# A change to a kernel

A Trainium2 kernel in raw Bass. Each change is traced through the code before it is run; then its result is given, and at the end why.

## The inputs

From the reference program:

~~~python
kernel_name = 'mk_vit_tower_d1_tok_img768_r4_e944db'
~~~

The reference program's inputs, by name, type and shape:

~~~text
x: float32 [64, 4, 96, 96]
L0_tok_ln1_g: float32 [4096]
L0_tok_ln1_b: float32 [4096]
L0_tok_W_proj: float32 [4096, 192]
L0_tok_b_proj: float32 [192]
L0_tok_ln2_g: float32 [192]
L0_tok_ln2_b: float32 [192]
L0_attn_theta: float32 [96]
L0_attn_W_combine: float32 [192, 96]
L0_ffn_router_w: float32 [8, 192]
L0_ffn_Wg: float32 [8, 768, 192]
L0_ffn_Wu: float32 [8, 768, 192]
L0_ffn_Wd: float32 [8, 192, 768]
~~~

## The kernel

This version passes the check below. Parts that the changes do not touch are left out, as marked.

~~~python
import math
from contextlib import ExitStack
import concourse.bass as bass
from concourse import mybir
def vit_tower(nc, x, ln1_g, ln1_b, w_proj, b_proj, ln2_g, ln2_b, theta, w_comb, router,
              w_exp, out, slot_x):
    f32 = mybir.dt.float32
    f16 = mybir.dt.float16
    bf16 = mybir.dt.bfloat16
    i32 = mybir.dt.int32
    u32 = mybir.dt.uint32
    ALU = mybir.AluOpType
    ACT = mybir.ActivationFunctionType
    AX = mybir.AxisListType.X
    TILES, P, KT, TOKX = x.shape
    TOK = TOKX - 1
    ONE_Q = TOK // 32 * 32
    D = w_proj.shape[1]
    D2 = D - P
    KD = KT * P
    SEQ = 9
    IMGS = TOK // SEQ
    SPARE = 128
    NTOK = out.shape[0] - SPARE
    LAST = NTOK - (TILES - 1) * TOK
# ... lines 26 to 29 left out
    HA = HEADS // HB
# ... lines 31 to 33 left out
    E, _, EW = w_exp.shape
    HID = 768
    W2 = 2 * HID
    BLK = 256
    STEPS = HID // BLK
    HT = BLK // P
    CHUNK = P
    MORE = (2 * NTOK - 1) // CHUNK
    CHUNKS = E + MORE
    ROW = D + (P - D2) + 2
    NP = 8
# ... lines 45 to 47 left out
    GROUPS = [(0, 2), (2, 4), (4, 5)]
    EPS = 1e-5
    BIG = 512.0
    MAGIC = 1.5 * 2.0 ** 23
# ... lines 52 to 54 left out
    RSQRT_SEED = float(0x5F1FFFF9)
    RSQRT_FIRST = 0.703952253
    RSQRT_BACK = (2.38924456, 3.0 / RSQRT_FIRST ** 2)
    RSQRT_GAIN = 0.5 * (1 + 3.2e-7) * RSQRT_FIRST ** 3
# ... lines 59 to 71 stand in the diff
        return splits_of(n, on_pool(n))
    def spread(ap, dim, n):
        shape = list(ap.shape)
        shape[dim] = n
        return ap.broadcast_to(shape)
    ctx = ExitStack()
    with ctx:
        def sb(name, shape, dt=f32):
            return ctx.enter_context(nc.sbuf_tensor(name, shape, dt))
        def sem(name):
            return ctx.enter_context(nc.semaphore(name))
# ... lines 83 to 91 left out
        GS = 4
# ... lines 93 to 97 left out
        def carve(size, dt=f32):
            nonlocal at
            at += size
            assert at <= E * EW
            return flat[:, at - size:at].bitcast(dt)
        diff = carve(P, i32)
        part = carve(TOK, i32)
# ... lines 105 to 111 stand in the diff
        home_i = carve(E, i32)
        away_i = carve(E, i32)
# ... lines 114 to 118 left out
        share = sb("share", [P, 1])
# ... lines 120 to 123 left out
        before = sb("before", [P, P], bf16)
        mask = sb("mask", [P, 2, TOK], f16)
        c_iota = sb("c_iota", [P, MORE, E])
        home = sb("home", [P, E])
        away = sb("away", [P, E])
        pow8 = sb("pow8", [P, MORE])
        e_valid = sb("e_valid", [P, TILES, E])
        row_no = sb("row_no", [P, TILES])
# ... lines 132 to 175 left out
        xs = sb("xs", [P, TILES, 2, ROW])
# ... lines 177 to 180 left out
        gexp = sb("gexp", [P, TILES])
        wsel = sb("wsel", [P, 3, TILES])
        hot = sb("hot", [P, 2, TILES, E])
        either = sb("either", [P, TILES + 1, E], bf16)
        place = sb("place", [P, TILES + 1, E])
        val = sb("val", [P, TILES, E])
        slot_val = sb("slot_val", [P, TILES, E])
        full = sb("full", [P, E])
        HALF = E // 2
        cum = sb("cum", [P, 2, HALF + E])
        base = sb("base", [P, E])
        posm = sb("posm", [P, 2, TILES, E])
        posf = sb("posf", [P, 2, TILES])
        posi = sb("posi", [P, 2, TILES], u32)
        cmp = sb("cmp", [P, MORE, E])
        cexp = sb("cexp", [P, MORE])
        word = sb("word", [P, 1])
        wordi = sb("wordi", [P, 1], i32)
        wboth = sb("wboth", [P, 3, TILES, E])
        meta = sb("meta", [P, TILES, E, 3], f16)
# ... lines 201 to 208 left out
        xc = reuse_shared(4 * ROW).rearrange("p (j w) -> p j w", j=4)
        x1h = reuse_shared(2 * CHUNK, f16).rearrange("p (j k t) -> p j k t", j=2, k=2)
        x1l = reuse_shared(CHUNK, f16).rearrange("p (j t) -> p j t", j=2)
        act = reuse_shared(2 * BLK).rearrange("p (j n) -> p j n", j=2)
        hid = reuse_shared(2 * BLK).rearrange("p (j n) -> p j n", j=2)
        hh = reuse_shared(BLK, f16).rearrange("p (j h t) -> p j h t", j=2, h=HT)
        hl = reuse_shared(BLK, bf16).rearrange("p (j h t) -> p j h t", j=2, h=HT)
# ... lines 216 to 225 left out
        BANK = 512
        ps = ctx.enter_context(nc.psum_tensor("ps", [P, 8 * BANK], f32))
        def pcol(b, off, n, rows=P):
            return ps[0:rows, b * BANK + off:b * BANK + off + n]
# ... lines 230 to 241 left out
        def scratch(g, n, off=0):
# ... lines 243 to 254 left out
        blank_out = sem("blank_out")
        pool_consts = sem("pool_consts")
# ... lines 257 to 285 left out
        xs_ready = sem("xs_ready")
# ... lines 287 to 289 left out
        xnT_done = sem("xnT_done")
        xnT_ready = sem("xnT_ready")
# ... lines 292 to 305 stand in the diff
        xh_ready = sem("xh_ready")
        xcT_ready = sem("xcT_ready")
        gu_done = sem("gu_done")
# ... lines 309 to 317 stand in the diff
        vchain = sem("vchain")
        pchain = sem("pchain")
# ... lines 320 to 325 stand in the diff
            if j >= 1:
                eng.wait_ge(sq_used_vec if vec_ssq(t) else sq_used_pool, (NG - 1) * (t // 2) + j)
# ... lines 328 to 338 left out
        def wait_split(eng, n):
            for pool in (True, False):
# ... lines 341 to 347 stand in the diff
            to = 2 * e * EW + j * PW
            if e < ACT_EXPERTS:
                eng.wait_ge(hi_done, n + 1)
            else:
                eng.wait_ge(high_in[e - ACT_EXPERTS], 16)
                eng.wait_ge(stage_in[n % STAGES], 16 * (n // STAGES + 1))
            ops.tensor_tensor(lo_w[:, to + EW:to + EW + PW], stage[:, n % STAGES, :], hi_w[:, to:to + PW],
                              ALU.subtract).then_inc(split_pool if on_pool(n) else split_vec, 1)
        block = ctx.enter_context(nc.Block())
        @block.sync
        def _(sp):
            def load_x(t, q):
                ks = slice(q * KT // XQ, (q + 1) * KT // XQ)
                wait_tok(sp, t - 2, q)
                sp.wait_ge(sq_ready, squared(t - 2, (q + 1) * NG // XQ - 1))
                if t < 4:
                    sp.wait_ge(sq_ready, squared(1, (q + 1) * NG // XQ - 1))
                sp.dma_start(xbuf[:, t % 2, ks, :], x[t, :, ks, :]).then_inc(x_in[t % 2][q], 16)
            def load_w(j):
                ks = slice(j * KC, (j + 1) * KC)
                sp.dma_start(wraw[:, ks, :], wsrc[:, ks, :]).then_inc(w_in[j], 16)
            def load_pieces(n0, n1):
                for n in range(n0, n1):
                    e, j = divmod(n, NP)
                    k = n % STAGES
                    if n >= STAGES:
                        sp.wait_ge(split_pool if on_pool(n - STAGES) else split_vec, splits(n - STAGES))
                    sp.dma_start(stage[:, k, :], w_exp[e, :, j * PW:(j + 1) * PW]).then_inc(stage_in[k], 16)
            sp.dma_start(gcol[:, :], ln1_g).then_inc(gain_in, 16)
            sp.dma_start(bcol[:, :], ln1_b).then_inc(bias_in, 16)
            wsrc = w_proj.rearrange("(p k) d -> p k d", p=P)
            for j in range(NW):
                ks = slice(j * KC, (j + 1) * KC)
                load_w(j)
                for t in range(2):
                    sp.dma_start(xbuf[:, t, ks, :], x[t, :, ks, :]).then_inc(first_in[t][j], 16)
            for dst, src in ((theta_b, theta), (bproj_b, b_proj), (ln2g_b, ln2_g), (ln2b_b, ln2_b)):
                sp.dma_start(dst[:, :], spread(src.rearrange("(o n) -> o n", o=1), 0, P)).then_inc(consts_in, 16)
            sp.dma_start(wcomb[:, :], w_comb).then_inc(consts_in, 16)
            sp.dma_start(rt1[:, :], router[0:P, :]).then_inc(consts_in, 16)
            sp.dma_start(rt2[:, :], router[P:D, :]).then_inc(consts_in, 16)
# ... lines 389 to 402 left out
            load_pieces(9, 11)
            load_x(4, 1)
            load_x(4, 2)
            load_pieces(11, 13)
# ... lines 407 to 414 stand in the diff
            sp.dma_start(slots[:, :, ROW - 2:ROW - 1].bitcast(i32), spare_row[:, :].rearrange("p (c o) -> p c o", o=1),
                         allow_slow_non_contiguous=True).then_inc(blank_out, 16)
            load_pieces(22, 44)
            sp.wait_ge(xn_ready, len(GROUPS))
# ... lines 419 to 431 stand in the diff
        def _(pool):
            steps = [0]
            def link(ins):
                steps[0] += 1
                ins.then_inc(pchain, 1)
                pool.wait_ge(pchain, steps[0])
# ... lines 438 to 451 left out
            for b in range(HB):
                r = slice(32 * b, 32 * b + 32)
                link(g.iota(part[r, :], pattern=[[0, TOK]], base=0, channel_multiplier=1))
                link(g.iota(imgd[r, :, :], pattern=[[1, IMGS], [0, SEQ]], base=0, channel_multiplier=-1))
            g.iota(e1_i[:, :], pattern=[[1, E]], base=1, channel_multiplier=0)
            g.iota(c_iota_i[:, :, :], pattern=[[1, MORE], [0, E]], base=0, channel_multiplier=0)
# ... lines 458 to 464 stand in the diff
                for j in range(j0, j1):
                    pool.wait_ge(sq_ready, squared(t, j))
# ... lines 467 to 470 left out
            def rests(n0, n1):
                for n in range(n0, n1):
                    if on_pool(n):
                        take_rest(pool, g, n)
            def low_parts(gr):
# ... lines 476 to 478 left out
                g.tensor_tensor(parts[0:TOK, t0:t1, P + P:], xs[0:TOK, t0:t1, 0, 0:P], parts[0:TOK, t0:t1, 0:P],
                                ALU.subtract).then_inc(parts_ready, 1)
# ... lines 481 to 510 left out
            pool.wait_ge(blank_out, 48)
# ... lines 512 to 515 left out
            for t in range(TILES):
                for k in range(2):
                    g.iota(xs[:, t, k, ROW - 2:ROW - 1].bitcast(i32), pattern=[[0, 1]], base=t * TOK, channel_multiplier=1)
            rests(24, 30)
            low_parts(0)
            low_parts(1)
# ... lines 522 to 578 stand in the diff
                    rows = TOK if t < TILES - 1 else LAST
                    pool.indirect_dma_start(
                        out=slot_x, out_offset=bass.IndirectOffsetOnAxis(ap=posi[0:rows, k, t:t + 1], axis=0),
# ... lines 582 to 609 stand in the diff
        def _(sc):
            a = nc.scalar
            def squares(t, j0, j1):
                for j in range(j0, j1):
                    wait_x(sc, t, j)
                    if j == 0:
                        if t == 2:
                            sc.wait_ge(csum_ready, 1)
                        elif t > 2:
                            sc.wait_ge(ssq_done, 5 - t)
                    elif t < 2:
                        wait_added(sc, t, j - 1)
                    elif j > 2:
                        wait_added(sc, t, j - 2)
                    else:
                        wait_added(sc, j % 2 if t == 2 else t - 1, NG - 1 if t == 2 or j == 1 else NG - 2)
                    dst = ssq(t) if j == 0 else term(t, j)
                    a.activation(dst, xbuf[:, t % 2, j * GS:(j + 1) * GS, 0:TOK], ACT.Square).then_inc(sq_ready, 1)
            def high_parts(n0, n1):
                for n in range(n0, min(n1, ACT_EXPERTS * NP)):
                    e, j = divmod(n, NP)
                    to = 2 * e * EW + j * PW
                    if n == NP * 2:
                        sc.wait_ge(csum_ready, 1)
                    sc.wait_ge(stage_in[n % STAGES], 16 * (n // STAGES + 1))
                    a.copy(hi_w[:, to:to + PW], stage[:, n % STAGES, :]).then_inc(hi_done, 1)
            def cosine_of(gr):
                t0, t1 = GROUPS[gr]
                n = t1 - t0
                sc.wait_ge(angle_ready, gr + 2)
                a.activation(in_group(gr, n * Q, n * Q, TOK), in_group(gr, 0, n * Q, TOK), ACT.Sin,
                             bias=halfpi[0:TOK, 0:1], scale=-FULL_TURN).then_inc(cos_ready, 1)
            def repeat(gr, l):
                t0, t1 = GROUPS[gr]
                n = t1 - t0
                sc.wait_ge(halves_ready, 2 * gr + l + 1)
                if gr == 2 and l == 0:
                    sc.wait_ge(qT_done, 1)
# ... lines 648 to 667 left out
            def rows(g):
# ... lines 669 to 782 left out
            sc.wait_ge(gap_ready, 1)
            a.activation(gexp[0:TOK, :], gap[0:TOK, :], ACT.Exp).then_inc(gexp_ready, 1)
            table(6, ACT.Silu)
            def silu(n):
                sc.wait_ge(gu_done, n + 1)
                if n >= 2:
# ... lines 789 to 809 stand in the diff
            rows_high(0)
            both_choices(1)
            for n in range(NSTEP):
                c, r = divmod(n, STEPS)
# ... lines 814 to 825 left out
        def _(dve):
            v = nc.vector
            steps = [0]
            def link(ins):
                steps[0] += 1
                ins.then_inc(vchain, 1)
# ... lines 832 to 838 stand in the diff
                return steps[0]
            def rsqrt(t0, n, vv, w):
# ... lines 841 to 894 left out
            def square_adds(t, j0, j1):
                total = pcol(2, 0, GS * TOK).rearrange("p (k t) -> p k t", k=GS)
# ... lines 897 to 1013 left out
            def queries(g):
# ... lines 1015 to 1025 left out
                v.tensor_tensor(low, qs, high, ALU.subtract).then_inc(halves_ready, 1)
# ... lines 1027 to 1034 left out
            def normed(g0, g1):
# ... lines 1036 to 1042 left out
                normalize(g0, t0, t1, lambda t: xs[0:TOK, t, 0, 0:D], lambda t: h1[0:TOK, t, :]).then_inc(xn_ready, g1 - g0)
            def choose(g):
                t0, t1 = GROUPS[g]
                n = t1 - t0
                ts = slice(t0, t1)
                choice = in_group(g, 256, 2 * n, TOK).rearrange("p (t k) -> p t k", k=2)
                first = in_group(g, 256 + 2 * n, n * E, TOK).rearrange("p (t e) -> p t e", e=E)
# ... lines 1050 to 1055 left out
                    last = v.max_index(topi[0:TOK, t, :], top[0:TOK, t, :], logit[0:TOK, t, :])
                link(last)
                link(v.tensor_scalar(choice, topi[0:TOK, ts, 0:2], 1.0, None, ALU.add))
# ... lines 1059 to 1065 stand in the diff
            square_adds(3, 1, 4)
            queries(0)
            square_adds(3, 4, NG)
# ... lines 1069 to 1090 left out
            v.tensor_tensor(gap[0:TOK, :], top[0:TOK, :, 1], top[0:TOK, :, 0], ALU.subtract).then_inc(gap_ready, 1)
            def pick(c, val_c):
                if c >= PB:
                    dve.wait_ge(xcT_done, c - PB + 3)
                v.tensor_tensor(picks(c)[0:TOK], spread(slot1[0:TOK, :].rearrange("p (o c) -> p o c", o=1), 1, TILES),
                                spread(val_c, 2, CHUNK), ALU.is_equal).then_inc(picks_ready, 1)
            dve.wait_ge(ranks_done, 1)
            te = TILES * E
            ranks = pcol(6, 0, te).rearrange("p (t e) -> p t e", e=E)
            chosen = ps[0:TOK, 6 * BANK + te + E:6 * BANK + 2 * te + E].rearrange("p (t e) -> p t e", e=E)
# ... lines 1101 to 1121 stand in the diff
                v.tensor_tensor(x1l[:, c % 2, :], pcol(7, 0, CHUNK), x1h[:, c % 2, 0, :], ALU.subtract)
                v.tensor_tensor(x1h[D2:P, c % 2, 1, :], ps[D2:P, 7 * BANK + CHUNK:7 * BANK + 2 * CHUNK], x1h[D2:P, c % 2, 1, :],
                                ALU.subtract).then_inc(xcT_ready, 1)
            def slot_facts(c):
                dve.wait_ge(xcT_done, c + 3)
                dve.wait_ge(xcT_ready, c + 3)
                facts = pcol(7, 3 * CHUNK, 3)
# ... lines 1129 to 1151 stand in the diff
            mm = nc.tensor.matmul
            tr = nc.tensor.transpose
            def embed(t, k0, k1):
                m = TOKX if t == 0 else TOK
                dst = ps[0:m, emb_at(t):emb_at(t) + D + 1]
# ... lines 1157 to 1192 left out
            def scores(t):
# ... lines 1194 to 1196 left out
                for b in range(HB):
                    r = slice(32 * b, 32 * b + 32)
                    dst = ps[0:TOK, (3 + b) * BANK:(3 + b) * BANK + HA * TOK]
# ... lines 1200 to 1279 left out
            pe.wait_ge(q_ready, len(GROUPS))
# ... lines 1281 to 1293 left out
            pe.wait_ge(either_ready, len(GROUPS))
# ... lines 1295 to 1300 left out
            def seat(c):
                for t in range(TILES):
                    rows = TOK if t < TILES - 1 else LAST
                    mm(pcol(7, 3 * CHUNK, 3), picks(c)[0:rows, t, :], meta[0:rows, t, c, :], start=t == 0, stop=t == TILES - 1)
# ... lines 1305 to 1316 stand in the diff
                        for t in range(TILES):
                            rows = TOK if t < TILES - 1 else LAST
                            last = mm(pcol(7, part_n * CHUNK, CHUNK), parts[0:rows, t, part_n * P:(part_n + 1) * P], picks(c)[0:rows, t, :],
                                      start=t == 0, stop=t == TILES - 1)
# ... lines 1321 to 1327 stand in the diff
            keep_busy(5, 1)
            word_reg = pe.alloc_register("chunk_word")
            offs = [pe.alloc_register(f"expert_off{k}") for k in range(2)]
            TOP = 8 ** MORE - 1
            def offset(c):
                return c * 2 * EW if c < E else pe.snap(offs[c % 2], min_val=0, max_val=(E - 1) * 2 * EW)
            def part_w(which, off, col, n):
                w = hi_w if which == 0 else lo_w
                if isinstance(off, int):
                    at = off + which * EW + col
                    return w[:, at:at + n]
                return w[:, bass.ds(off + (which * EW + col), n)]
            def gate_up(n, off):
# ... lines 1341 to 1348 stand in the diff
                mm(dst, x1h[:, c % 2, 1, :], part_w(0, off, k2, 2 * BLK), start=False, stop=False)
# ... lines 1350 to 1357 stand in the diff
            def down(n, off):
# ... lines 1359 to 1364 stand in the diff
                    k = r * HT + h
                    col = 2 * W2 + k * D
                    end = k == STEPS * HT - 1
# ... lines 1368 to 1375 stand in the diff
                    if c < E:
                        wait_split(pe, NP * (c + 1) - 1)
                    if c == E:
                        pe.wait_ge(word_ready, 1)
                        pe.reg_mov(word_reg, pe.value_load(wordi[0:1, 0:1], min_val=0, max_val=TOP))
                    if c >= E:
                        w0 = pe.snap(word_reg, min_val=0, max_val=TOP)
# ... lines 1383 to 1389 stand in the diff
                if n >= 2:
                    down(n - 2, offset((n - 2) // STEPS))
            down(NSTEP - 2, offset(CHUNKS - 1))
            turn_hidden(NSTEP - 1)
            down(NSTEP - 1, offset(CHUNKS - 1))
def kernel(x, L0_tok_ln1_g, L0_tok_ln1_b, L0_tok_W_proj, L0_tok_b_proj, L0_tok_ln2_g, L0_tok_ln2_b,
# ... lines 1396 to 1399 left out
    P, PATCH, SEQ, IMGS, TILES, BLK = 128, 32, 9, 13, 5, 256
# ... lines 1401 to 1403 left out
    K = tok.shape[1]
    KT = K // P
    TOK = IMGS * SEQ
    full = np.zeros((TILES * TOK, K), tok.dtype)
    full[:B * SEQ] = tok
    full = np.concatenate([full.reshape(TILES, TOK, K), np.ones((TILES, 1, K), tok.dtype)], axis=1)
    xt = full.reshape(TILES, TOK + 1, P, KT).transpose(0, 2, 3, 1)
    Wg, Wu, Wd = (np.asarray(a) for a in (L0_ffn_Wg, L0_ffn_Wu, L0_ffn_Wd))
    E, HID, D = Wg.shape
# ... lines 1413 to 1433 left out
    args.append(nc.dram_tensor("slot_x", (chunks * P, 2 * P + 2), mybir.dt.float32, kind="Internal").ap())
# ... lines 1435 to 1437 left out
~~~

## The check

Each version is built for the chip and then run in the instruction-level simulator with its race detector on. The run must end, and the outputs must be finite and agree with the reference within bounds. A version can fail by a data race, a semaphore race, a deadlock, NaN or inf, wrong values, a read of memory that it has not written, or a refusal by the build. The simulator fills memory that was never written with NaN and refuses most reads of bytes that still belong to an earlier tile.

## Change 1, to the kernel above

~~~diff
--- before.py
+++ after.py
@@ -59,13 +59,15 @@
     EARLY = 4
     YB = 4
     PB = 4
-    POOL_PIECES = 40
+    POOL_PIECES = 42
+    LATE_PIECES = (50,53,56,59,62,63)
+    STORED = 5
     ACT_EXPERTS = 3
     XQ = 4
     def scaled_by(times):
         return 1.0 / (RSQRT_GAIN * times) ** 2
     def on_pool(n):
-        return n < POOL_PIECES
+        return n < POOL_PIECES or n in LATE_PIECES
     def splits_of(n, pool):
         return sum(on_pool(i) == pool for i in range(n + 1))
     def splits(n):
@@ -105,7 +107,7 @@
         imgd = carve(TOK, i32).rearrange("p (i r) -> p i r", i=IMGS)
         mask_f = carve(3 * TOK).rearrange("p (a t) -> p a t", a=3)
         blank = carve(ROW)
-        spare_row = carve(MORE, i32)
+        spare_row = carve(CHUNKS - STORED, i32)
         theta_b = carve(Q)
         e1_i = carve(E, i32)
         c_iota_i = carve(MORE * E, i32).rearrange("p (c e) -> p c e", e=E)
@@ -292,14 +294,13 @@
         logits_done = sem("logits_done")
         gap_ready = sem("gap_ready")
         gexp_ready = sem("gexp_ready")
-        hot_ready = sem("hot_ready")
-        share_ready = sem("share_ready")
+        slots_ready = sem("slots_ready")
         either_ready = sem("either_ready")
         ranks_done = sem("ranks_done")
-        place_ready = sem("place_ready")
         meta_ready = sem("meta_ready")
         meta_read = sem("meta_read")
         word_ready = sem("word_ready")
+        ends_ready = sem("ends_ready")
         scattered = sem("scattered")
         xc_in = [sem(f"xc_in{j}") for j in range(4)]
         xcT_done = sem("xcT_done")
@@ -309,9 +310,9 @@
         act_ready = sem("act_ready")
         hid_ready = sem("hid_ready")
         hidT_done = sem("hidT_done")
+        down_step = sem("down_step")
         hh_ready = sem("hh_ready")
         hidT_ready = sem("hidT_ready")
-        down_done = sem("down_done")
         y_ready = sem("y_ready")
         y_out = [sem(f"y_out{j}") for j in range(YB)]
         out_base = sem("out_base")
@@ -320,6 +321,9 @@
         N_CONSTS = 7 * 16
         KC = KT // NW
         NSTEP = CHUNKS * STEPS
+        OWN = E * STEPS
+        def hid_at(n):
+            return pcol(4 + n % 2, 0, BLK)
         def vec_ssq(t):
             return t % 2 == 1
         def wait_added(eng, t, j):
@@ -341,7 +345,7 @@
                 if count := splits_of(n, pool):
                     eng.wait_ge(split_pool if pool else split_vec, count)
         def wait_rows(eng, c):
-            d = c - E
+            d = c - STORED
             eng.wait_ge(xc_in[d % 4], 16 * (d // 4 + 1))
         def take_rest(eng, ops, n):
             e, j = divmod(n, NP)
@@ -407,8 +411,8 @@
             load_x(4, 3)
             load_pieces(13, 15)
             sp.wait_ge(pool_consts, 1)
-            slots = slot_x.rearrange("(c p) w -> p c w", p=CHUNK)[:, E:CHUNKS, :]
-            sp.dma_start(slots[:, :, 0:ROW], spread(blank[:, :].rearrange("p (o w) -> p o w", o=1), 1, MORE)).then_inc(blank_out, 16)
+            slots = slot_x.rearrange("(c p) w -> p c w", p=CHUNK)[:, STORED:CHUNKS, :]
+            sp.dma_start(slots[:, :, 0:ROW], spread(blank[:, :].rearrange("p (o w) -> p o w", o=1), 1, CHUNKS - STORED)).then_inc(blank_out, 16)
             sp.dma_start(out[NTOK:NTOK + SPARE, :], blank[0:SPARE, 0:D]).then_inc(blank_out, 16)
             load_pieces(15, 22)
             sp.wait_ge(blank_out, 32)
@@ -419,13 +423,18 @@
             for a, n, rows in ((0, TILES - 1, TOK), (TILES - 1, 1, LAST)):
                 sp.dma_start(out[a * TOK:a * TOK + n * rows, :].rearrange("(t p) d -> p t d", p=rows),
                              h1[0:rows, a:a + n, :]).then_inc(out_base, 16)
-            load_pieces(44, NP * E)
-            sp.wait_ge(scattered, 16 * 2 * TILES)
-            for c in range(E, CHUNKS):
-                d = c - E
+            load_pieces(44, 57)
+            def load_rows(c):
+                d = c - STORED
                 if d >= 4:
                     sp.wait_ge(y_out[(c - 4) % YB], 16 * ((c - 4) // YB + 1))
                 sp.dma_start(xc[:, d % 4, :], slot_x[c * CHUNK:(c + 1) * CHUNK, :]).then_inc(xc_in[d % 4], 16)
+            sp.wait_ge(scattered, 16 * 2 * TILES)
+            for c in range(STORED, STORED + 4):
+                load_rows(c)
+            load_pieces(57, NP * E)
+            for c in range(STORED + 4, CHUNKS):
+                load_rows(c)
             for j in range(YB):
                 sp.wait_ge(y_out[j], 16 * (CHUNKS // YB))
         @block.gpsimd
@@ -458,7 +467,7 @@
             g.iota(home_i[:, :], pattern=[[CHUNK, E]], base=0, channel_multiplier=0)
             g.iota(away_i[:, :], pattern=[[-CHUNK, E]], base=(E - 1) * CHUNK, channel_multiplier=0)
             g.iota(validi[:, :], pattern=[[TOK, TILES]], base=0, channel_multiplier=1)
-            g.iota(spare_row[:, :], pattern=[[0, MORE]], base=NTOK, channel_multiplier=1).then_inc(pool_consts, 1)
+            g.iota(spare_row[:, :], pattern=[[0, CHUNKS - STORED]], base=NTOK, channel_multiplier=1).then_inc(pool_consts, 1)
             pool.wait_ge(pool_consts, 1)
             def square_adds(t, j0, j1):
                 acc = ssq(t)
@@ -522,57 +531,6 @@
             rests(30, 31)
             low_parts(2)
             rests(31, POOL_PIECES)
-            pool.wait_ge(hot_ready, len(GROUPS))
-            pool.wait_ge(place_ready, 1)
-            g.tensor_tensor(meta[0:TOK, :, :, 0], spread(row_no[0:TOK, :].rearrange("p (t o) -> p t o", o=1), 2, E),
-                            place[0:TOK, 0:TILES, :], ALU.subtract)
-            pool.wait_ge(share_ready, 1)
-            link(g.tensor_tensor(wsel[0:TOK, 1, :], wsel[0:TOK, 0, :], gexp[0:TOK, :], ALU.mult))
-            for k in range(2):
-                last = g.tensor_tensor(wboth[0:TOK, k], hot[0:TOK, k], spread(wsel[0:TOK, k, :].rearrange("p (t o) -> p t o", o=1), 2, E), ALU.mult)
-            link(last)
-            link(g.tensor_tensor(wboth[0:TOK, 2], wboth[0:TOK, 0], wboth[0:TOK, 1], ALU.add))
-            link(g.tensor_copy(meta[0:TOK, :, :, 1], wboth[0:TOK, 2]))
-            link(g.tensor_tensor(wboth[0:TOK, 0], wboth[0:TOK, 2], meta[0:TOK, :, :, 1], ALU.subtract))
-            g.tensor_scalar(meta[0:TOK, :, :, 2], wboth[0:TOK, 0], 4096.0, None, ALU.mult).then_inc(meta_ready, 1)
-            def over(w):
-                return spread(w.rearrange("p (o e) -> p o e", o=1), 1, TILES)
-            link(g.tensor_scalar(full[:, :], place[:, TILES, :], 1.0 / CHUNK, -1.0 / CHUNK - 0.5 + 0.5 / CHUNK, ALU.mult, ALU.add))
-            link(g.tensor_scalar(full[:, :], full[:, :], MAGIC, None, ALU.add))
-            more, ends = cum[:, 0, HALF:], cum[:, 1, HALF:]
-            link(g.tensor_scalar(base[:, :], full[:, :], MAGIC, 0.0, ALU.subtract, ALU.max))
-            link(g.tensor_copy(more, base[:, :]))
-            link(g.tensor_tensor(ends, more, cum[:, 0, HALF - 1:HALF - 1 + E], ALU.add))
-            link(g.tensor_tensor(more, ends, cum[:, 1, HALF - 2:HALF - 2 + E], ALU.add))
-            link(g.tensor_tensor(ends, more, cum[:, 0, HALF - 4:HALF - 4 + E], ALU.add))
-            g.tensor_tensor(cmp[:, :, :], c_iota[:, :, :], spread(cum[:, 1:2, HALF:], 1, MORE), ALU.subtract)
-            link(g.tensor_tensor(base[:, :], ends, base[:, :], ALU.subtract))
-            g.tensor_scalar(cmp[:, :, :], cmp[:, :, :], 0.0, None, ALU.is_ge)
-            link(g.tensor_scalar(base[:, :], base[:, :], float(CHUNK), None, ALU.mult))
-            g.tensor_tensor(cmp[:, :, 0:4], cmp[:, :, 0:4], cmp[:, :, 4:8], ALU.add)
-            link(g.tensor_tensor(base[:, :], base[:, :], away[:, :], ALU.add))
-            g.tensor_tensor(cmp[:, :, 0:2], cmp[:, :, 0:2], cmp[:, :, 2:4], ALU.add)
-            link(g.tensor_scalar(posm[0:TOK, 0], place[0:TOK, 0:TILES, :], float(CHUNK), None, ALU.is_ge))
-            g.tensor_tensor(cexp[:, :], cmp[:, :, 0], cmp[:, :, 1], ALU.add)
-            link(g.tensor_tensor(posm[0:TOK, 0], posm[0:TOK, 0], over(base[0:TOK, :]), ALU.mult))
-            g.tensor_scalar(cexp[:, :], cexp[:, :], float(E - 1), None, ALU.min)
-            link(g.tensor_tensor(posm[0:TOK, 1], place[0:TOK, 0:TILES, :], over(home[0:TOK, :]), ALU.add))
-            g.tensor_tensor(cexp[:, :], cexp[:, :], pow8[:, :], ALU.mult)
-            link(g.tensor_tensor(val[0:TOK], posm[0:TOK, 0], posm[0:TOK, 1], ALU.add))
-            g.tensor_tensor(cexp[:, 0:4], cexp[:, 0:4], cexp[:, 4:8], ALU.add)
-            for k in range(2):
-                last = g.tensor_tensor(posm[0:TOK, k], hot[0:TOK, k], val[0:TOK], ALU.mult)
-            link(last)
-            g.tensor_tensor(cexp[:, 0:2], cexp[:, 0:2], cexp[:, 2:4], ALU.add)
-            link(g.tensor_tensor(posm[0:TOK, :, :, 0:4], posm[0:TOK, :, :, 0:4], posm[0:TOK, :, :, 4:8], ALU.add))
-            g.tensor_tensor(word[:, :], cexp[:, 0:1], cexp[:, 1:2], ALU.add)
-            link(g.tensor_tensor(posm[0:TOK, :, :, 0:2], posm[0:TOK, :, :, 0:2], posm[0:TOK, :, :, 2:4], ALU.add))
-            g.tensor_copy(wordi[:, :], word[:, :]).then_inc(word_ready, 1)
-            link(g.tensor_tensor(posf[0:TOK], posm[0:TOK, :, :, 0], posm[0:TOK, :, :, 1], ALU.add))
-            link(g.tensor_copy(posi[0:TOK, :, :], posf[0:TOK, :, :]))
-            for k in range(2):
-                last = g.tensor_copy(xs[0:TOK, :, k, ROW - 1:ROW].rearrange("p t o -> p (t o)"), wsel[0:TOK, k, :])
-            link(last)
             def scatter_rows(n0, n1):
                 for n in range(n0, n1):
                     t, k = divmod(n, 2)
@@ -582,28 +540,48 @@
                         in_=xs[0:rows, t, k, :], in_offset=None).then_inc(scattered, 16)
             def add_out(c):
                 pool.wait_ge(y_ready, c + 1)
-                if c < E:
+                if c < STORED:
                     rows = slot_row[:, c:c + 1]
                 else:
                     wait_rows(pool, c)
-                    rows = xc[:, (c - E) % 4, ROW - 2:ROW - 1].bitcast(u32)
+                    rows = xc[:, (c - STORED) % 4, ROW - 2:ROW - 1].bitcast(u32)
                 if c:
                     pool.wait_ge(y_out[(c - 1) % YB], 16 * ((c - 1) // YB + 1))
                 pool.indirect_dma_start(
                     out=out, out_offset=bass.IndirectOffsetOnAxis(ap=rows, axis=0),
                     in_=yc[:, c % YB, :], in_offset=None, compute_op=ALU.add).then_inc(y_out[c % YB], 16)
+            def expert_word():
+                pool.wait_ge(ends_ready, 1)
+                link(g.tensor_tensor(cmp[:, :, :], c_iota[:, :, :], spread(cum[:, 1:2, HALF:], 1, MORE), ALU.subtract))
+                link(g.tensor_scalar(cmp[:, :, :], cmp[:, :, :], 0.0, None, ALU.is_ge))
+                link(g.tensor_tensor(cmp[:, :, 0:4], cmp[:, :, 0:4], cmp[:, :, 4:8], ALU.add))
+                link(g.tensor_tensor(cmp[:, :, 0:2], cmp[:, :, 0:2], cmp[:, :, 2:4], ALU.add))
+                link(g.tensor_tensor(cexp[:, :], cmp[:, :, 0], cmp[:, :, 1], ALU.add))
+                link(g.tensor_scalar(cexp[:, :], cexp[:, :], float(E - 1), None, ALU.min))
+                link(g.tensor_tensor(cexp[:, :], cexp[:, :], pow8[:, :], ALU.mult))
+                link(g.tensor_tensor(cexp[:, 0:4], cexp[:, 0:4], cexp[:, 4:8], ALU.add))
+                link(g.tensor_tensor(cexp[:, 0:2], cexp[:, 0:2], cexp[:, 2:4], ALU.add))
+                link(g.tensor_tensor(word[:, :], cexp[:, 0:1], cexp[:, 1:2], ALU.add))
+                g.tensor_copy(wordi[:, :], word[:, :]).then_inc(word_ready, 1)
             pool.wait_ge(blank_out, 48)
-            pool.wait_ge(xs_ready, len(GROUPS))
+            pool.wait_ge(slots_ready, 1)
+            pool.wait_ge(xs_ready, 1)
+            scatter_rows(0, 4)
+            pool.wait_ge(xs_ready, 2)
+            scatter_rows(4, 8)
             pool.wait_ge(out_base, 32)
             add_out(0)
-            scatter_rows(0, 2)
+            pool.wait_ge(xs_ready, len(GROUPS))
+            scatter_rows(8, 10)
             add_out(1)
-            scatter_rows(2, 5)
+            rests(LATE_PIECES[0], LATE_PIECES[1])
             add_out(2)
-            scatter_rows(5, 8)
+            rests(LATE_PIECES[1], LATE_PIECES[3])
             add_out(3)
-            scatter_rows(8, 10)
+            rests(LATE_PIECES[3], LATE_PIECES[5])
             add_out(4)
+            rests(LATE_PIECES[5], NP * E)
+            expert_word()
             for c in range(5, CHUNKS):
                 add_out(c)
         @block.scalar
@@ -789,21 +767,26 @@
                     sc.wait_ge(hid_ready, n - 1)
                 a.activation(act[:, n % 2, :], pcol(n % 3, 0, BLK), ACT.Silu).then_inc(act_ready, 1)
             def hidden_high(n):
-                sc.wait_ge(hidT_done, n + 1)
-                a.copy(hh[:, n % 2], pcol(4 + n % 2, 0, BLK).rearrange("p (h t) -> p h t", h=HT)).then_inc(hh_ready, 1)
+                if n < OWN:
+                    sc.wait_ge(hid_ready, n + 1)
+                    if n >= 2:
+                        sc.wait_ge(down_step, n - 1)
+                else:
+                    sc.wait_ge(hidT_done, n - OWN + 1)
+                a.copy(hh[:, n % 2], hid_at(n).rearrange("p (h t) -> p h t", h=HT)).then_inc(hh_ready, 1)
             def rows_high(c):
                 sc.wait_ge(xcT_done, c + 1)
                 a.copy(x1h[:, c % 2], pcol(7, 0, 2 * CHUNK).rearrange("p (k t) -> p k t", k=2)).then_inc(xh_ready, 1)
-                if c < E:
+                if c < STORED:
                     a.copy(x1l[:, c % 2, :], pcol(7, 2 * CHUNK, CHUNK)).then_inc(xcT_ready, 1)
             def finish(c):
-                sc.wait_ge(down_done, c + 1)
-                if c < E:
+                sc.wait_ge(down_step, (c + 1) * STEPS)
+                if c < STORED:
                     sc.wait_ge(meta_read, c + 1)
                     w = slot_w[:, 0, c:c + 1]
                 else:
                     wait_rows(sc, c)
-                    w = xc[:, (c - E) % 4, ROW - 1:ROW]
+                    w = xc[:, (c - STORED) % 4, ROW - 1:ROW]
                 if c >= YB:
                     sc.wait_ge(y_out[c % YB], 16 * (c // YB))
                 a.activation(yc[:, c % YB, :], pcol(Y_BANKS[c % 2], 0, D), ACT.Copy, scale=w).then_inc(y_ready, 1)
@@ -832,7 +815,8 @@
                 dve.wait_ge(vchain, steps[0])
             def rests(n0, n1):
                 for n in range(n0, n1):
-                    take_rest(dve, v, n)
+                    if not on_pool(n):
+                        take_rest(dve, v, n)
             def begin(ins):
                 steps[0] += 1
                 ins.then_inc(vchain, 1)
@@ -1059,7 +1043,7 @@
                 v.tensor_tensor(first, e_valid[0:TOK, ts], spread(choice[:, :, 0:1], 2, E), ALU.is_equal)
                 link(v.tensor_tensor(hot[0:TOK, 1, ts], e_valid[0:TOK, ts], spread(choice[:, :, 1:2], 2, E), ALU.is_equal))
                 v.tensor_tensor(either[0:TOK, ts, :], first, hot[0:TOK, 1, ts], ALU.add).then_inc(either_ready, 1)
-                v.tensor_copy(hot[0:TOK, 0, ts], first).then_inc(hot_ready, 1)
+                v.tensor_copy(hot[0:TOK, 0, ts], first)
             first_norm(0)
             second_norm(0)
             angles(0)
@@ -1101,21 +1085,74 @@
             dve.wait_ge(either_ready, len(GROUPS))
             link(v.scalar_tensor_tensor(chosen, ranks[0:TOK], 1.0, either[0:TOK, 0:TILES, :], ALU.add, ALU.mult))
             pick(0, chosen[:, :, 0:1])
-            v.tensor_copy(place[:, :, :].rearrange("p t e -> p (t e)"), pcol(6, 0, te + E)).then_inc(place_ready, 1)
             v.tensor_copy(slot_val[0:TOK], chosen)
             pick(1, chosen[:, :, 1:2])
             dve.wait_ge(picks_ready, 2)
             dve.wait_ge(gexp_ready, 1)
-            link(v.tensor_scalar(wsel[0:TOK, 2, :], gexp[0:TOK, :], 1.0, None, ALU.add))
-            v.reciprocal(wsel[0:TOK, 0, :], wsel[0:TOK, 2, :]).then_inc(share_ready, 1)
+            room = 6 * BANK + 128
+            def beside(n, rows=TOK):
+                nonlocal room
+                room += n
+                assert room <= 7 * BANK
+                return ps[0:rows, room - n:room]
+            def by_expert(w):
+                return w.rearrange("p (t e) -> p t e", e=E)
+            def over(w):
+                return spread(w.rearrange("p (o e) -> p o e", o=1), 1, TILES)
+            def along(w):
+                return spread(w.rearrange("p (t o) -> p t o", o=1), 2, E)
+            counts = pcol(6, te, E)
+            near, far = ranks[0:TOK], by_expert(beside(te))
+            total, share, second = beside(TILES), beside(TILES), beside(TILES)
+            both, slot = by_expert(beside(te)), by_expert(beside(te))
+            fulls, mores, ends = beside(E, P), beside(E, P), beside(E, P)
+            more_s, ends_s = cum[:, 0, HALF:], cum[:, 1, HALF:]
+            v.tensor_scalar(far, near, float(CHUNK), None, ALU.is_ge)
+            v.tensor_tensor(posm[0:TOK, 1], near, over(home[0:TOK, :]), ALU.add)
+            v.tensor_tensor(meta[0:TOK, :, :, 0], along(row_no[0:TOK, :]), near, ALU.subtract)
+            v.tensor_scalar(total, gexp[0:TOK, :], 1.0, None, ALU.add)
+            link(v.tensor_scalar(fulls, counts, 1.0 / CHUNK, -1.0 / CHUNK - 0.5 + 0.5 / CHUNK, ALU.mult, ALU.add))
+            v.reciprocal(share, total)
+            link(v.tensor_scalar(fulls, fulls, MAGIC, None, ALU.add))
+            v.tensor_tensor(second, share, gexp[0:TOK, :], ALU.mult)
+            v.tensor_scalar(base[:, :], fulls, MAGIC, 0.0, ALU.subtract, ALU.max)
+            v.tensor_scalar(mores, fulls, MAGIC, 0.0, ALU.subtract, ALU.max)
+            link(v.tensor_scalar(more_s, fulls, MAGIC, 0.0, ALU.subtract, ALU.max))
+            v.tensor_tensor(both, hot[0:TOK, 0], along(share), ALU.mult)
+            v.tensor_tensor(wboth[0:TOK, 1], hot[0:TOK, 1], along(second), ALU.mult)
+            v.tensor_copy(xs[0:TOK, :, 0, ROW - 1:ROW].rearrange("p t o -> p (t o)"), share)
+            v.tensor_copy(xs[0:TOK, :, 1, ROW - 1:ROW].rearrange("p t o -> p (t o)"), second)
+            v.tensor_tensor(ends, mores, cum[:, 0, HALF - 1:HALF - 1 + E], ALU.add)
+            link(v.tensor_tensor(ends_s, mores, cum[:, 0, HALF - 1:HALF - 1 + E], ALU.add))
+            v.tensor_tensor(both, both, wboth[0:TOK, 1], ALU.add)
+            v.tensor_tensor(mores, ends, cum[:, 1, HALF - 2:HALF - 2 + E], ALU.add)
+            link(v.tensor_tensor(more_s, ends, cum[:, 1, HALF - 2:HALF - 2 + E], ALU.add))
+            v.tensor_copy(meta[0:TOK, :, :, 1], both)
+            v.tensor_tensor(ends_s, mores, cum[:, 0, HALF - 4:HALF - 4 + E], ALU.add).then_inc(ends_ready, 1)
+            link(v.tensor_tensor(ends, mores, cum[:, 0, HALF - 4:HALF - 4 + E], ALU.add))
+            v.tensor_tensor(wboth[0:TOK, 0], both, meta[0:TOK, :, :, 1], ALU.subtract)
+            link(v.tensor_tensor(fulls, ends, base[:, :], ALU.subtract))
+            v.tensor_scalar(meta[0:TOK, :, :, 2], wboth[0:TOK, 0], 4096.0, None, ALU.mult).then_inc(meta_ready, 1)
+            link(v.scalar_tensor_tensor(base[:, :], fulls, float(CHUNK), away[:, :], ALU.mult, ALU.add))
+            link(v.tensor_tensor(far, far, over(base[0:TOK, :]), ALU.mult))
+            link(v.tensor_tensor(slot, far, posm[0:TOK, 1], ALU.add))
+            for k in range(2):
+                last = v.tensor_tensor(posm[0:TOK, k], hot[0:TOK, k], slot, ALU.mult)
+            link(last)
+            link(v.tensor_reduce(posf[0:TOK].rearrange("p k t -> p (k t)"), posm[0:TOK].rearrange("p k t e -> p (k t) e"), AX, ALU.add))
+            v.tensor_copy(posi[0:TOK, :, :], posf[0:TOK, :, :]).then_inc(slots_ready, 1)
             def gate(n):
                 dve.wait_ge(act_ready, n + 1)
-                if n >= 2:
-                    dve.wait_ge(hidT_done, n - 1)
-                v.tensor_tensor(hid[:, n % 2, :], act[:, n % 2, :], pcol(n % 3, BLK, BLK), ALU.mult).then_inc(hid_ready, 1)
+                if n >= OWN + 2:
+                    dve.wait_ge(hidT_done, n - OWN - 1)
+                elif 2 <= n < OWN:
+                    dve.wait_ge(hh_ready, n - 1)
+                    dve.wait_ge(hidT_ready, n - 1)
+                dst = hid_at(n) if n < OWN else hid[:, n % 2, :]
+                v.tensor_tensor(dst, act[:, n % 2, :], pcol(n % 3, BLK, BLK), ALU.mult).then_inc(hid_ready, 1)
             def hidden_low(n):
                 dve.wait_ge(hh_ready, n + 1)
-                v.tensor_tensor(hl[:, n % 2], pcol(4 + n % 2, 0, BLK).rearrange("p (h t) -> p h t", h=HT), hh[:, n % 2],
+                v.tensor_tensor(hl[:, n % 2], hid_at(n).rearrange("p (h t) -> p h t", h=HT), hh[:, n % 2],
                                 ALU.subtract).then_inc(hidT_ready, 1)
             def rows_low(c):
                 dve.wait_ge(xh_ready, c + 1)
@@ -1129,23 +1166,23 @@
                 v.tensor_scalar(slot_row[:, c:c + 1], facts[:, 0:1], spare_id[:, 0:1], None, ALU.add)
                 link(v.tensor_copy(slot_w[:, 1, c:c + 1], facts[:, 1:2]))
                 v.scalar_tensor_tensor(slot_w[:, 0, c:c + 1], facts[:, 2:3], 1.0 / 4096, slot_w[:, 1, c:c + 1], ALU.mult, ALU.add).then_inc(meta_read, 1)
-            rests(POOL_PIECES, POOL_PIECES + 2)
-            rest = POOL_PIECES + 2
+            mine = [n for n in range(NP * E) if not on_pool(n)]
+            rests(mine[0], mine[1] + 1)
+            done = 2
             for n in range(NSTEP):
                 c, r = divmod(n, STEPS)
                 gate(n)
                 if n >= 1:
                     hidden_low(n - 1)
-                if r == 1 and E <= c + 1 < CHUNKS:
+                if r == 1 and STORED <= c + 1 < CHUNKS:
                     rows_low(c + 1)
-                if r == 1 and c + 2 < E:
+                if r == 1 and c + 2 < STORED:
                     pick(c + 2, slot_val[0:TOK, :, c + 2:c + 3])
-                if r == 2 and 1 <= c <= E:
+                if r == 2 and 1 <= c <= STORED:
                     slot_facts(c - 1)
-                for _ in range(2 if n < 3 else 1):
-                    if rest < NP * E:
-                        rests(rest, rest + 1)
-                        rest += 1
+                if done < len(mine):
+                    take_rest(dve, v, mine[done])
+                    done += 1
             hidden_low(NSTEP - 1)
         @block.tensor
         def _(pe):
@@ -1305,12 +1342,12 @@
             def turn_rows(c):
                 if c:
                     pe.wait_ge(xcT_ready, c)
-                if 3 <= c <= E + 2:
+                if 3 <= c <= STORED + 2:
                     pe.wait_ge(meta_read, c - 2)
-                if 0 <= c - 2 < E:
+                if 0 <= c - 2 < STORED:
                     pe.wait_ge(meta_ready, 1)
                     seat(c - 2)
-                if c < E:
+                if c < STORED:
                     pe.wait_ge(picks_ready, c + 1)
                     pe.wait_ge(parts_ready, len(GROUPS))
                     for part_n in range(3):
@@ -1321,7 +1358,7 @@
                     last.then_inc(xcT_done, 1)
                 else:
                     wait_rows(pe, c)
-                    d = c - E
+                    d = c - STORED
                     tr(pcol(7, 0, CHUNK), xc[:, d % 4, 0:P], ident[:, :])
                     tr(pcol(7, CHUNK, CHUNK), xc[:, d % 4, P:P + CHUNK], ident[:, :]).then_inc(xcT_done, 1)
             turn_rows(0)
@@ -1341,8 +1378,18 @@
                 c, r = divmod(n, STEPS)
                 if n >= 3:
                     pe.wait_ge(hid_ready, n - 2)
+                k1, k2 = 2 * BLK * r, W2 + 2 * BLK * r
+                if c < E:
+                    for j in range(2 * HT):
+                        dst = pcol(n % 3, j * P, CHUNK)
+                        mm(dst, part_w(0, off, k1 + j * P, P), x1h[:, c % 2, 0, :], start=True, stop=False)
+                        mm(dst, part_w(1, off, k1 + j * P, P), x1h[:, c % 2, 0, :], start=False, stop=False)
+                        mm(dst, part_w(0, off, k1 + j * P, P), x1l[:, c % 2, :], start=False, stop=False)
+                        mm(dst, part_w(0, off, k2 + j * P, P), x1h[:, c % 2, 1, :], start=False, stop=False)
+                        last = mm(dst, part_w(1, off, k2 + j * P, P), x1h[:, c % 2, 1, :], start=False, stop=True)
+                    last.then_inc(gu_done, 1)
+                    return
                 dst = pcol(n % 3, 0, 2 * BLK)
-                k1, k2 = 2 * BLK * r, W2 + 2 * BLK * r
                 mm(dst, x1h[:, c % 2, 0, :], part_w(0, off, k1, 2 * BLK), start=True, stop=False)
                 mm(dst, x1h[:, c % 2, 0, :], part_w(1, off, k1, 2 * BLK), start=False, stop=False)
                 mm(dst, x1l[:, c % 2, :], part_w(0, off, k1, 2 * BLK), start=False, stop=False)
@@ -1350,8 +1397,7 @@
                 mm(dst, x1h[:, c % 2, 1, :], part_w(1, off, k2, 2 * BLK), start=False, stop=True).then_inc(gu_done, 1)
             def turn_hidden(n):
                 pe.wait_ge(hid_ready, n + 1)
-                if n >= 2:
-                    pe.wait_ge(hidT_ready, n - 1)
+                pe.wait_ge(hidT_ready, n - 1)
                 for h in range(HT):
                     last = tr(pcol(4 + n % 2, h * P, P), hid[:, n % 2, h * P:(h + 1) * P], ident[:, :])
                 last.then_inc(hidT_done, 1)
@@ -1359,6 +1405,8 @@
                 c, r = divmod(n, STEPS)
                 y = pcol(Y_BANKS[c % 2], 0, D)
                 pe.wait_ge(hidT_ready, n + 1)
+                if r == 0 and c == 1:
+                    pe.wait_ge(slots_ready, 1)
                 if r == 0 and c >= 2:
                     pe.wait_ge(y_ready, c - 1)
                 for h in range(HT):
@@ -1368,8 +1416,7 @@
                     mm(y, hh[:, n % 2, h, :], part_w(0, off, col, D), start=k == 0, stop=False)
                     mm(y, hh[:, n % 2, h, :], part_w(1, off, col, D), start=False, stop=False)
                     last = mm(y, hl[:, n % 2, h, :], part_w(0, off, col, D), start=False, stop=end)
-                if r == STEPS - 1:
-                    last.then_inc(down_done, 1)
+                last.then_inc(down_step, 1)
             for n in range(NSTEP):
                 c, r = divmod(n, STEPS)
                 if r == 0:
@@ -1383,7 +1430,7 @@
                         pe.reg_mov(offs[c % 2], ((w0 >> (3 * (c - E))) & 7) * (2 * EW))
                     pe.wait_ge(xcT_ready, c + 1)
                 gate_up(n, offset(c))
-                if n >= 1:
+                if n > OWN:
                     turn_hidden(n - 1)
                 if r == 1 and c + 1 < CHUNKS:
                     turn_rows(c + 1)
~~~

### Trace

1. Hunks in diff order.
- Constants: `POOL_PIECES` 42, `LATE_PIECES`, `STORED = 5`; `on_pool` widened.
- `spare_row` carve widened to `CHUNKS - STORED`.
- Semaphores: `hot_ready`, `share_ready`, `place_ready`, `down_done` go; `slots_ready`, `ends_ready`, `down_step` come.
- `OWN`, and `hid_at(n)` in banks 4 and 5. `wait_rows` is based on `STORED`.
- SP: blank fill from chunk 5; rows of chunks 5..8 load before pieces 57..63.
- Pool: the `meta`/slot arithmetic is removed, scatters are regrouped, late rests and `expert_word` added.
- ACT: `hidden_high`, `rows_high` and `finish` waits.
- DVE: slot arithmetic in bank 6, `gate` to PSUM, rests by list.
- PE: swapped operands for `c < E`, turns only from `OWN`, `down_step`, and a `slots_ready` wait.

2. Shapes. `W2 = 1536`, `STEPS = 3` and `E` is 8 (`cmp` folds 4, 2, 1), so `OWN = 24`. The fold of `cexp` gives `MORE = 8`, so `CHUNKS = 16` and `NSTEP = 48`. `spare_row` has 11 columns. `slots[:, :, ...]` spans chunks 5..15, also 11, and `spread(..., CHUNKS - STORED)` matches. `pool_consts` still follows the iota.

3. Does the swapped `gate_up` compute the transposed result? For `j` = 0..3, `dst` is 128 columns of bank `n%3`. The weight slice `k1 + j*P` gives gate for j=0,1 and up for j=2,3. Output partitions are hidden units and columns are tokens. The five products match the old five. Each `start=True` clears the bank's bits but not its data, and each group stops before the next starts, so earlier columns survive. The silu reads columns 0..255 and `gate` multiplies by 256..511, leaving `(h t)`, exactly what `down` takes as `hh[:, n%2, h, :]`.

4. Banks 4 and 5 for n < 24. `gate(0)` follows `act_ready` 1, hence `gu_done` 1, which follows `keep_busy(5, 1)` on PE; the Trainium skill's tensor engine page has matmuls complete in program order. At n=2 `gate` waits `hh_ready` 1 (ACT has read step 0) and `hidT_ready` 1 (DVE has). At n=12 both are 11, naming step 10. At n=23 both are 22, naming step 21, same bank 5. Each `gate` has one PSUM input, `pcol(n%3,...)`, and an fp32 output, both legal.

5. The handover at 24. `gate(24)` and `gate(25)` write SBUF `hid`, whose slots have had no earlier step. PE turns step 24 in iteration 25: `hid_ready` 25 and `hidT_ready` 23, so step 22 has left bank 4, including ACT's read since `hidden_low` follows `hh_ready`. Step 25 waits 24, covering step 23 in bank 5. `gate(26)` waits `hidT_done` 1, the turn of 24. The last turn is 47, count 24, and `hidden_high(47)` waits 47-24+1 = 24.

6. Is `hh` overwritten too soon? `hidden_high(2)` waits `down_step` 1, i.e. `down(0)`. At n=23 it waits 22, `down(21)`. From 24 the turn follows `down(n-2)` on PE. `hl` is protected through `hh_ready`. `finish(0)` waits 3 and `finish(15)` waits 48. In the opposite direction, `down(n-2)` needs `hidden_low(n-2)`, issued in DVE's iteration n-1. No cycle is visible; the ACT loop order is left out.

7. Bank 6 space. `ranks` takes 0..39, `counts` 40..47, `chosen` 48..87. `beside` starts at 128 and takes 40+15+80+24 = 159, ending at 287 of 512. Names are disjoint.

8. Two PSUM inputs would read the second as zero, by the PSUM page of the Trainium skill. Checked: `near` with `home`; `row_no` with `near`; `share` with `gexp`; `hot` with `share`; `mores` with `cum`; `both` with `wboth`; `both` with `meta`; `ends` with `base`; `fulls` with `away`; `far` with `base`; `far` with `posm`; `hot` with `slot`. The duplicates `more_s`/`ends_s` exist so that one side is SBUF. One PSUM input each.

9. DVE read-after-write, which program order alone does not protect. `total` is read by `reciprocal` after the first link; `share` by `second` after the next; `mores` and `more_s` after the third. `ends`, `ends_s`, `both` and `wboth` are each separated by a link. `meta[...,1]` is read after the `ends` link; `wboth[0]` after the `fulls` link. `base`, `far`, `slot`, `posm` and `posf` are chained by links. The prefix sum uses shifts 1, 2, 4 as before. `ends_s` is complete when `ends_ready` fires and is never rewritten. The reduction over 8 experts replaces three halvings, with one nonzero entry.

10. Can PE write bank 6 meanwhile? `down(3)` waits `slots_ready`; any earlier `down(0)` waits `hidT_ready` 1, which DVE issues after the whole section. Closed either way, though the `Y_BANKS` line is left out.

11. Scatter inputs. `posi` and both `ROW - 1` columns precede `slots_ready`. The `ROW - 2` iotas are Pool's own, and the removed links used to order them before the DMA. What orders them now? `take_rest(41)` waits `stage_in`, whose load waited for the split of piece 41-`STAGES`; Pool's splits of 24 and later come after the iotas. That holds for `STAGES` up to 17; its value is left out. `load_pieces(9, 11)` split around x loads suggests a small ring.

12. Partial waits: `xs_ready` 1 before tiles 0,1, 2 before tiles 2,3, 3 before tile 4. This matches `GROUPS`, if one increment is made per group in order; those ACT lines are left out.

13. Pieces. Pool owns 0..41 and six late ones, 48; DVE owns 16: 42..49, 51, 52, 54, 55, 57, 58, 60, 61. DVE takes 2, then one per step, ending at n=13. Pool takes 50 after chunk 1, 53 and 56 after 2, 59 and 62 after 3, 63 after 4. PE chunk 6 needs 50 and 53; chunk 7 needs 63, after `y_ready` 5, which chunk 4 gives.

14. Does the SP order deadlock? Piece 57 waits for all ten scatters, the last after `add_out(0)`, needing only `down_step` 3. DVE reaches 57 at n=10, long after the steps that feed it. `load_rows(9)` waits `y_out[1]` 32, `add_out(5)`. Chunk 8 needs `word_ready`, which Pool gives right after chunk 4, before `add_out(5)`. `add_out(5)` does not precede it.

15. Row turns at the new border. `turn_rows(6)` seats chunk 4; `slot_facts(4)` at n=17 waits `xcT_done` 7 and `xcT_ready` 7. `turn_rows(7)` waits `meta_read` 5. `turn_rows(5)` waits `xc_in[0]` 16. `rows_low(5)` at n=13 starts where ACT's `x1l` copy stops. `pick(4)` is the last.

16. Names. DVE's body now assigns `share`, shadowing `share = sb("share", [P, 1])` for that whole function. A use in its left-out lines would stop the build; the printed ones show none.

17. Weighing. No printed fault stands. The riskiest new access is `gate` writing banks 4 and 5, closed by `dve.wait_ge(hh_ready, n - 1)` with `hidT_ready`. Remaining doubt rests on `STAGES`, `xs_ready` and `share` in unseen lines. The forecast is a pass.

Verdict before the run: it passes the check (chance of passing: 77 in 100).

### Result

The version passed the check. It also gave the right result on a Trainium2 chip.

## Why change 1 passed

A near version deadlocked:

~~~text
DeadlockException: Deadlock detected!
simulate(): machine quiescent with 5 timeline(s) still parked — deadlock:
  Core 0: ACT waits for PE, PE waits for DVE, DVE waits for ACT.
  Core 0: ACT is stuck at I-1101 (EventSemaphore, just before kernel.py:754): gu_done (Sem205) is 21 and must be >= 22. PE I-3688 (Matmult, kernel.py:1374) would add 1, but comes 20 instructions after I-3668, where PE is stuck; 26 more instructions would add to it.
  Core 0: PE is stuck at I-3668 (EventSemaphore, just before kernel.py:1370): split_vec (Sem148) is 25 and must be >= 26. DVE I-2140 (TensorTensor, kernel.py:356) would add 1, but comes 4 instructions after I-2134, where DVE is stuck.
[cut]
~~~

From that version to this one (the hunks that bear on the fault; 9 others are left out):

~~~diff
--- before.py
+++ after.py
@@ -60,5 +60,7 @@
     YB = 4
     PB = 4
-    POOL_PIECES = 38
+    POOL_PIECES = 42
+    LATE_PIECES = (50,53,56,59,62,63)
+    STORED = 5
     ACT_EXPERTS = 3
     XQ = 4
@@ -66,5 +68,5 @@
         return 1.0 / (RSQRT_GAIN * times) ** 2
     def on_pool(n):
-        return n < POOL_PIECES
+        return n < POOL_PIECES or n in LATE_PIECES
     def splits_of(n, pool):
         return sum(on_pool(i) == pool for i in range(n + 1))
@@ -568,6 +575,13 @@
             scatter_rows(8, 10)
             add_out(1)
+            rests(LATE_PIECES[0], LATE_PIECES[1])
+            add_out(2)
+            rests(LATE_PIECES[1], LATE_PIECES[3])
+            add_out(3)
+            rests(LATE_PIECES[3], LATE_PIECES[5])
+            add_out(4)
+            rests(LATE_PIECES[5], NP * E)
             expert_word()
-            for c in range(2, CHUNKS):
+            for c in range(5, CHUNKS):
                 add_out(c)
         @block.scalar
@@ -802,5 +816,6 @@
             def rests(n0, n1):
                 for n in range(n0, n1):
-                    take_rest(dve, v, n)
+                    if not on_pool(n):
+                        take_rest(dve, v, n)
             def begin(ins):
                 steps[0] += 1
@@ -1152,6 +1167,7 @@
                 link(v.tensor_copy(slot_w[:, 1, c:c + 1], facts[:, 1:2]))
                 v.scalar_tensor_tensor(slot_w[:, 0, c:c + 1], facts[:, 2:3], 1.0 / 4096, slot_w[:, 1, c:c + 1], ALU.mult, ALU.add).then_inc(meta_read, 1)
-            rests(POOL_PIECES, POOL_PIECES + 2)
-            rest = POOL_PIECES + 2
+            mine = [n for n in range(NP * E) if not on_pool(n)]
+            rests(mine[0], mine[1] + 1)
+            done = 2
             for n in range(NSTEP):
                 c, r = divmod(n, STEPS)
@@ -1159,14 +1175,13 @@
                 if n >= 1:
                     hidden_low(n - 1)
-                if r == 1 and E <= c + 1 < CHUNKS:
+                if r == 1 and STORED <= c + 1 < CHUNKS:
                     rows_low(c + 1)
-                if r == 1 and c + 2 < E:
+                if r == 1 and c + 2 < STORED:
                     pick(c + 2, slot_val[0:TOK, :, c + 2:c + 3])
-                if r == 2 and 1 <= c <= E:
+                if r == 2 and 1 <= c <= STORED:
                     slot_facts(c - 1)
-                for _ in range(2 if n < 2 else 1):
-                    if rest < NP * E:
-                        rests(rest, rest + 1)
-                        rest += 1
+                if done < len(mine):
+                    take_rest(dve, v, mine[done])
+                    done += 1
             hidden_low(NSTEP - 1)
         @block.tensor
~~~

The place easiest to break is the supply of weight remainders. PE runs `wait_split(pe, NP * (c + 1) - 1)` before each of the first eight chunks, and DVE takes pieces after `gate(n)`, which needs PE's `gate_up(n)`. Every DVE piece for chunk 7 must therefore be taken by iteration 20. This rule comes from the code.

In the near version `POOL_PIECES = 38` gives DVE 26 pieces. It takes 2 ahead of the loop, 2 each at n = 0 and 1, then one each. That makes 25 after n = 20, and the 26th follows `gate(21)`. The message agrees: `split_vec` is 25 and must be >= 26, and `gu_done` is 21 and must be >= 22. DVE I-2134 is likely `gate(21)` waiting on `act_ready`; its value is cut. I-2140 would supply the missing piece.

Here `n < POOL_PIECES or n in LATE_PIECES` leaves DVE 16 pieces, and `take_rest(dve, v, mine[done])` ends at n = 13. The kernel before the change had 24, finished at n = 18 by `2 if n < 3`.

Pool's last piece, 63, follows `add_out(4)`. That needs `y_ready` 5, so `finish(4)` must see `down_step` 15, from `down(14)` in PE iteration 16, and `meta_read` 5, from `slot_facts(4)` in DVE iteration 17. Neither needs PE to pass its chunk-7 wait at 21.

The trace in hindsight. The forecast was right. Step 13 decided it: 16 DVE pieces, "ending at n=13", and Pool's 63 after `y_ready` 5. It never stated the deadline, iteration 20, which the near version misses by one piece.

Step 14 is false in "needing only down_step 3": `finish(0)` also waits `meta_read` 1, given by `slot_facts(0)` at n = 5. DVE reaches piece 57 at n = 10, so no cycle follows.

Steps 6, 10, 11, 12 and 16 lean on left-out lines (ACT loop order, `Y_BANKS`, `STAGES`, `xs_ready`, uses of `share`). Step 11's small ring is a guess. The pass settles for the check that the `share` shadowing does not stop the build and that no race is flagged on the `ROW - 2` columns or partial `xs_ready` waits.

To carry over. When a change moves pieces of work between engines whose loop also depends on the consumer, count each producer's pieces up to the last iteration it can reach before the consumer's wait, and compare with the value waited for.
